# A change to a kernel

A Trainium2 kernel in raw Bass. Each change is traced through the code before it is run; then its result is given, and at the end why.

## The inputs

The reference program's inputs, by name, type and shape:

~~~text
L0_attn_x: float32 [2, 1024, 128]
L0_attn_Wq: float32 [16, 8, 8]
L0_attn_Wk: float32 [16, 8, 8]
L0_attn_Wv: float32 [16, 8, 8]
L0_attn_W_O: float32 [128, 128]
L0_ffn_Wqkv: float32 [6, 128, 3072]
L0_ffn_q_scale: float32 [6, 64]
L0_ffn_k_scale: float32 [6, 64]
L0_ffn_Wo: float32 [6, 1024, 128]
L0_ffn_ln_g: float32 [6, 128]
L0_ffn_ln_b: float32 [6, 128]
L0_ffn_W1: float32 [6, 128, 682]
L0_ffn_b1: float32 [6, 682]
L0_ffn_W2: float32 [6, 341, 128]
L0_ffn_b2: float32 [6, 128]
~~~

## The kernel

This version passes the check below. Parts that the changes do not touch are left out, as marked.

~~~python
from contextlib import ExitStack
import numpy as np
import concourse.bass as bass
from concourse import mybir
F32 = mybir.dt.float32
BF16 = mybir.dt.bfloat16
I32 = mybir.dt.int32
ALU = mybir.AluOpType
ACT = mybir.ActivationFunctionType
AX_X = mybir.AxisListType.X
P = 128
BANK = 512
PAIR = 2 * BANK
# ... lines 14 to 17 left out
A_HEADS = 16
A_DIM = 8
A_SLOT = 32
A_PER_GROUP = P // A_SLOT
A_GROUPS = A_HEADS // A_PER_GROUP
HEADS = 16
HEAD_DIM = 64
HALF = HEAD_DIM // 2
WINDOW = 32
SIM_SCALE = 8.0
INNER = HEADS * HEAD_DIM
CHUNKS = INNER // P
WPT = P // WINDOW
GROUP = 4
def rotary_constants(n):
# ... lines 33 to 41 left out
    tab_c = np.zeros((n, 2, HEAD_DIM), f)
    tab_s = np.zeros((n, 2, HEAD_DIM), f)
# ... lines 44 to 48 left out
def mask_constants():
    i = np.arange(P)
    ident = np.eye(P, dtype=np.float32)
# ... lines 52 to 61 left out
        self.engine, self.passed = engine, {}
    def wait_ge(self, sem, value):
        if value > self.passed.get(sem.name, 0):
            self.passed[sem.name] = value
            self.engine.wait_ge(sem, value)
class Count:
    def __init__(self):
        self.n = 0
    def up(self, by=1):
# ... lines 71 to 83 stand in the diff
    tiles = seq // P
    all_tiles = batches * tiles
    ff = ins["W2"].shape[1]
    ff_rows = [min(P, ff - P * c) for c in range((ff + P - 1) // P)]
    nf = len(ff_rows)
    assert dim == P and ins["Wqkv"].shape[2] == 3 * INNER
# ... lines 90 to 92 left out
    with ExitStack() as ctx:
        def sb(name, shape, dt=F32):
            return ctx.enter_context(nc.sbuf_tensor(name, shape, dt))
        S = {name: ctx.enter_context(nc.semaphore(name)) for name in SEMAPHORES}
        banks = ctx.enter_context(nc.psum_tensor("banks", [P, 4, PAIR], F32))
# ... lines 98 to 100 left out
        def carve(owner, words):
            at = used_words[owner]
            used_words[owner] = at + words
            assert used_words[owner] <= ARENA
            return arena[:, at:at + words]
        ident = sb("ident", [P, P])[:, :]
        MASKS = 3 * P + 4 * WINDOW
        cst_b = sb("cst_b", [P, MASKS], BF16)
        ident_b = cst_b[:, 0:P]
        mask_rows, mask_cols = cst_b[:, P:2 * P], cst_b[:, 2 * P:3 * P]
        win_b = sb("win_b", [P, 2, 8, 2 * WINDOW], BF16)
        base_c, base_s = sb("base_c", [P, tiles, 2, HEAD_DIM]), sb("base_s", [P, tiles, 2, HEAD_DIM])
        X = sb("X", [P, all_tiles, P])
# ... lines 114 to 124 left out
        qk_gain = sb("qk_gain", [P, 2, HEAD_DIM])
        tab_cl, tab_sl = sb("tab_cl", [P, tiles, 2, HEAD_DIM]), sb("tab_sl", [P, tiles, 2, HEAD_DIM])
        ss, rn = sb("ss", [P, 2 * HEADS]), sb("rn", [P, 2 * HEADS])
        mx_t, sm_t, rs_o = sb("mx_t", [P, HEADS]), sb("sm_t", [P, HEADS]), sb("rs_o", [P, HEADS])
# ... lines 129 to 155 stand in the diff
        ya = carve("A", seq).rearrange("p (t d) -> p t d", d=P)
        cat = carve("A", all_tiles * P).rearrange("p (t d) -> p t d", d=P)
        def stack(*shape):
            flat = carve("F", int(np.prod(shape)))
            names = " ".join("abc"[:len(shape)])
            return flat.rearrange(f"p ({names}) -> p {names}", **dict(zip("abc", shape))) if len(shape) > 1 else flat
        PTs = [stack(2 * HEADS, P).rearrange("p (s h) q -> p s h q", s=2) for _ in range(2)]
        xfT = [stack(seq + 1) for b in range(batches)]
        PB, QT = stack(HEADS, 2 * WINDOW), stack(CHUNKS, P)
        xsT = [stack(seq + 1) for b in range(batches)]
# ... lines 166 to 176 left out
        vp_body_in = [ctx.enter_context(nc.semaphore(f"vp_body{i}")) for i in range(3)]
        stack_in = [ctx.enter_context(nc.semaphore(f"stack{i}")) for i in range(RING)]
        rows_in = [ctx.enter_context(nc.semaphore(f"rows{i}")) for i in range(RING)]
        def of_tile(n):
# ... lines 181 to 192 stand in the diff
            return sum(1 for n in range(i, tile_count, 3) if n % tiles)
        last_on, pair_of, before = {}, {}, {}
        turns = Count()
        def place(use, n_pairs, *readers):
            i = turns.n % n_pairs
# ... lines 198 to 233 stand in the diff
        for s in range(steps):
            if s < n_tiles and s % GROUP == 0:
                place(("xsT", s // GROUP), 4, "xs_ready", 2 * (s // GROUP) + 2)
            if 0 <= s - 7 < n_tiles:
                place(("wo", s - 7), 4, "x_attn", s - 7 + 1)
            if 0 <= s - 6 < n_tiles:
                place(("pv", s - 6), 4, "ot", s - 6 + 1)
# ... lines 241 to 264 left out
        def tensor_program(e):
            w = Once(e)
            def pair(*use):
                if before[use]:
                    w.wait_ge(S[before[use][0]], before[use][1])
                return banks[:, pair_of[use], :]
            def a_project(b):
                ps = pair("a_xT", b)
                w.wait_ge(S["ident_in"], 16)
                w.wait_ge(S["x_norm"], (b + 1) * tiles)
                for t in range(tiles):
                    last = e.transpose(ps[:, P * t:P * (t + 1)], X[:, b * tiles + t, :], ident)
                last.then_inc(S["a_xT"], 1)
                for m in range(2):
                    ps = pair("a_proj", b, m)
                    w.wait_ge(S["a_xnT"], b + 1)
                    w.wait_ge(S["wdiag"], 3)
                    for c in range(seq // BANK):
                        last = e.matmul(ps[:, BANK * c:BANK * (c + 1)], w_diag[m], xnT[:, BANK * c:BANK * (c + 1)],
# ... lines 284 to 342 stand in the diff
                w.wait_ge(S["a_acc"], g + 1)
                for t in range(tiles):
                    last = e.transpose(ps[:, P * t:P * (t + 1)], accT[:, P * t:P * (t + 1)], ident)
                last.then_inc(S["a_accT"], 1)
            def a_output(b):
                ps = pair("a_out", b)
                w.wait_ge(S["a_cat"], (b + 1) * A_GROUPS)
                w.wait_ge(S["wout_in"], 16)
                for t in range(tiles):
                    last = e.matmul(ps[:, P * t:P * (t + 1)], cat[:, b * tiles + t, :], w_out_a, start=True, stop=True)
# ... lines 353 to 380 stand in the diff
                if l:
                    w.wait_ge(S["x_ff"], G - batches * halves + 1)
                for k in range(GROUP):
                    last = e.transpose(ps[:, P * k:P * (k + 1)], X[:, b * tiles + half * GROUP + k, :], ident)
                last.then_inc(S["xsT"], 1)
            def project(n):
                l, b, t = of_tile(n)
                for m in range(2):
                    ps = pair("proj", n, m)
                    w.wait_ge(S["qk_in"], 16 * (l + 1))
                    w.wait_ge(S["xs_ready"], 2 * (n // GROUP) + 2)
                    for c in range(2):
                        at = m * INNER + BANK * c
# ... lines 394 to 403 left out
            def score(n):
# ... lines 405 to 424 left out
                for c in range(2):
                    at = 2 * INNER + BANK * c
# ... lines 427 to 462 left out
            def ff_back(G):
# ... lines 464 to 466 left out
                for k in range(GROUP):
                    at = (half * GROUP + k) * P
# ... lines 469 to 476 left out
            def ff_up(G):
                l, b, half = of_group(G)
                for c, n in enumerate(ff_rows):
                    ps = pair("f3", G, c)
                    w.wait_ge(S["xft"], G + 1)
                    for m in range(2):
                        at = m * ff + P * c
# ... lines 484 to 513 left out
        def vector_program(e):
            w = Once(e)
            ln_step, ss_step, mx_step, soft_step, f_step = Count(), Count(), Count(), Count(), Count()
# ... lines 517 to 545 left out
            def a_split(b, m):
                w.wait_ge(S["a_hi"], 2 * b + m + 1)
                w.wait_ge(S["a_lo"], 2 * b + m)
                e.tensor_tensor(rest, banks[:, pair_of["a_proj", b, m], :], parts[:, 0, :], ALU.subtract).then_inc(S["a_rest"], 1)
# ... lines 550 to 570 stand in the diff
                w.wait_ge(S["a_accT"], g + 1)
                w.wait_ge(S["a_cat"], g)
                e.reciprocal(a_sum, psv[:, :, :, A_DIM]).then_inc(S["a_recip"], 1)
                w.wait_ge(S["a_recip"], g + 1)
                e.tensor_tensor(
                    cat[:, b * tiles:(b + 1) * tiles, :].rearrange("p t (g j d) -> p t g j d", j=A_PER_GROUP, d=A_DIM)[:, :, g % A_GROUPS],
                    psv[:, :, :, 0:A_DIM], a_sum.unsqueeze(3).to_broadcast([P, tiles, A_PER_GROUP, A_DIM]),
                    ALU.mult).then_inc(S["a_cat"], 1)
            def a_output(b):
                w.wait_ge(S["a_out"], b + 1)
                w.wait_ge(S["xa_in"], 16 * (b + 1))
                if b:
                    w.wait_ge(S["ya_out"], 16 * b)
                e.tensor_tensor(ya.rearrange("p t d -> p (t d)"), banks[:, pair_of["a_out", b], :],
                                xa.rearrange("p t d -> p (t d)"), ALU.add).then_inc(S["a_y"], 1)
            for b in range(batches):
# ... lines 587 to 594 left out
                e.tensor_scalar(ln_v[:, 0:tiles], mean_var[:, 0:tiles, 1], EPS, None, ALU.add).then_inc(S["ln_step"], ln_step.up())
                ln_rsqrt(tiles, S["ln_step"], ln_step)
                for i in range(tiles):
                    e.tensor_scalar(xb[:, i, :], xb[:, i, :], mean_var[:, i, 0:1], ln_r[:, i:i + 1], ALU.subtract,
                                    ALU.mult).then_inc(S["x_norm"], 1)
                w.wait_ge(S["x_norm"], (b + 1) * tiles)
                if b == 0:
                    w.wait_ge(S["masks_in"], 16)
                    e.tensor_copy(cst_b[:, :], cst[:, 0:MASKS]).then_inc(S["masks_b"], 1)
                    w.wait_ge(S["masks_b"], 1)
                    for m in range(2):
                        at = 3 * P + 2 * WINDOW * m
                        e.tensor_copy(win_b[:, m, :, :], cst_b[:, at:at + 2 * WINDOW].unsqueeze(1).to_broadcast([P, 8, 2 * WINDOW])
                                      ).then_inc(S["masks_b"], 1)
                    for m in range(2):
# ... lines 610 to 630 stand in the diff
            def norms(n):
                w.wait_ge(S["sq"], 2 * n + 2)
                w.wait_ge(S["rn"], n)
                w.wait_ge(S["rc"], 2 * n)
                e.tensor_reduce(ss[:, :], qk_sq.rearrange("p m (h d) -> p (m h) d", d=HEAD_DIM), AX_X, ALU.add).then_inc(S["ss_sum"], 1)
                w.wait_ge(S["ss_sum"], n + 1)
                e.tensor_scalar(ss[:, :], ss[:, :], NORM_FLOOR ** 2, None, ALU.max).then_inc(S["ss_step"], ss_step.up())
                w.wait_ge(S["ss_step"], ss_step.n)
                e.tensor_scalar(rs_h[:, :], ss[:, :].bitcast(I32), 1, None, ALU.logical_shift_right).then_inc(S["ss_step"], ss_step.up())
                w.wait_ge(S["ss_step"], ss_step.n)
                e.tensor_scalar(rn[:, :].bitcast(I32), rs_h[:, :], -1.0, RSQRT_MAGIC, ALU.mult, ALU.add).then_inc(S["seed"], 1)
# ... lines 642 to 645 left out
                    e.tensor_tensor(qk_rot[:, m, :], qk_rot[:, m, :], qk_sw[:, m, :], ALU.add).then_inc(S["rot"], 1)
# ... lines 647 to 665 left out
            def subtract(n):
# ... lines 667 to 674 left out
            def rotate(n):
                l, b, t = of_tile(n)
                raw = qk_raw[n % 2]
# ... lines 678 to 741 left out
            w.wait_ge(S["ya_back"], 16)
            for t0 in range(0, all_tiles, GROUP):
                g = slice(t0, t0 + GROUP)
                w.wait_ge(S["x_ff"], n_groups - (all_tiles - t0) // GROUP + 1)
                e.tensor_tensor(YA[:, g, :], X[:, g, :], YA[:, g, :], ALU.add).then_inc(S["final"], 1)
        def scalar_program(e):
            w = Once(e)
# ... lines 749 to 755 stand in the diff
                w.wait_ge(S["a_proj"], 2 * b + m + 1)
                if m or b:
                    w.wait_ge(S["parts0_out"], 16 * (b + m))
                    w.wait_ge(S["parts1_out"], 16 * b)
                e.copy(parts[:, 0, :], banks[:, pair_of["a_proj", b, m], :]).then_inc(S["a_hi"], 1)
# ... lines 761 to 816 stand in the diff
                l, b, half = of_group(G)
                c0 = half * GROUP * P
                ps = banks[:, pair_of["xsT", G], :]
                w.wait_ge(S["xsT"], G + 1)
                w.wait_ge(S["v_proj"], max(0, GROUP * (G - 2)))
                w.wait_ge(S["proj"], max(0, 2 * GROUP * (G - 2)))
                e.copy(xsT[b][0:64, c0:c0 + GROUP * P], ps[0:64, 0:GROUP * P]).then_inc(S["xs_ready"], 1)
                e.copy(xsT[b][64:P, c0 + 1:c0 + 1 + GROUP * P], ps[64:P, 0:GROUP * P]).then_inc(S["xs_ready"], 1)
            def project(n):
                raw = qk_raw[n % 2]
# ... lines 827 to 900 left out
                    turn(s - 2)
                if s < n_tiles:
                    project(s)
# ... lines 904 to 921 stand in the diff
                w.wait_ge(S["tabs_in"], 32)
                w.wait_ge(S["rc"], 2 * all_tiles * l)
                w.wait_ge(S["sw"], 4 * all_tiles * l)
                e.tensor_tensor(tab_cl[:, :, :, :], base_c[:, :, :, :],
                                qk_gain[:, :, :].unsqueeze(1).to_broadcast([P, tiles, 2, HEAD_DIM]), ALU.mult).then_inc(S["tab_c"], 1)
                for d, o in ((0, HALF), (HALF, 0)):
# ... lines 928 to 938 stand in the diff
                e.memset(xfT[b][HEAD_DIM:P, 0:1], 0.0).then_inc(S["zero_xf"], 1)
                w.wait_ge(S["zero_xf"], b + 1)
            for i, PT in enumerate(PTs):
                e.memset(PT, 0.0).then_inc(S["zero_pt"], 1)
                w.wait_ge(S["zero_pt"], i + 1)
            def norms(n):
                y, v, t = rn[:, :], ss[:, :], rs_g[:, :]
                w.wait_ge(S["seed"], n + 1)
                for i in range(3):
                    e.tensor_tensor(t, y, y, ALU.mult).then_inc(S["newton"], newton.up())
                    w.wait_ge(S["newton"], newton.n)
                    e.tensor_tensor(t, t, v, ALU.mult).then_inc(S["newton"], newton.up())
                    w.wait_ge(S["newton"], newton.n)
                    e.tensor_scalar(t, t, -0.5, 1.5, ALU.mult, ALU.add).then_inc(S["newton"], newton.up())
# ... lines 953 to 959 left out
            def rotate(n):
                l, b, t = of_tile(n)
                raw = qk_raw[n % 2]
# ... lines 963 to 978 left out
                    e.tensor_copy(KT[n % 2][:, :, 0:WINDOW], KT[(n - 1) % 2][:, :, P:P + WINDOW]).then_inc(S["kp"], 1)
# ... lines 980 to 1001 left out
        def sync_program(e):
            w = Once(e)
            def load_layer(l):
# ... lines 1005 to 1011 left out
                for c, n in enumerate(ff_rows):
                    e.dma_start(w_2[s][0:n, c, :], ins["W2"][l, P * c:P * c + n, :]).then_inc(done, 16)
                    for m in range(2):
                        at = m * ff + P * c
# ... lines 1016 to 1021 left out
                w.wait_ge(S["proj"], 2 * all_tiles * l)
                e.dma_start(w_qkv[:, 0:2 * INNER], ins["Wqkv"][l, :, 0:2 * INNER]).then_inc(S["qk_in"], 16)
            def load_v(l):
                w.wait_ge(S["v_proj"], all_tiles * l)
                e.dma_start(w_qkv[:, 2 * INNER:3 * INNER], ins["Wqkv"][l, :, 2 * INNER:3 * INNER]).then_inc(S["v_in"], 16)
            def load_gains(l):
                w.wait_ge(S["tab_s"], 2 * l)
                w.wait_ge(S["tab_c"], l)
                for m, name in enumerate(("q_scale", "k_scale")):
                    e.dma_start(qk_gain[:, m, :], ins[name][l:l + 1, :].to_broadcast([P, HEAD_DIM])).then_inc(S[f"gain{m}_in"], 16)
            def load_stacks(g):
                b = g // A_GROUPS
                for j in range(A_PER_GROUP):
# ... lines 1035 to 1042 stand in the diff
                        rows = slice(ROWS // PARTS * s, ROWS // PARTS * (s + 1))
                        e.dma_start(QS[slot][rows, :], q[:, s:s + 1, :].to_broadcast([A_DIM, PARTS, seq])).then_inc(stack_in[slot], 16)
                    e.dma_start(KS[slot][0:ROWS, :], k.rearrange("d r n -> (d r) n").unsqueeze(0).to_broadcast([PARTS, ROWS // PARTS, seq])
                                ).then_inc(stack_in[slot], 16)
            def store_parts(b):
                for m in range(2):
# ... lines 1049 to 1059 stand in the diff
                e.dma_start(xa, x[b].rearrange("(e t) d -> e t d", t=tiles)).then_inc(S["xa_in"], 16)
                w.wait_ge(S["a_y"], b + 1)
                e.dma_start(scratch[b].rearrange("(e t) d -> e t d", t=tiles), ya).then_inc(S["ya_out"], 16)
            for b in range(batches):
                e.dma_start(X[:, b * tiles:(b + 1) * tiles, :], x[b].rearrange("(t p) d -> p t d", p=P)
                            ).then_inc(S["x_in" if b == 0 else "x_in1"], 16)
            e.dma_start(ident, consts[:, 0:P]).then_inc(S["ident_in"], 16)
            e.dma_start(cst, consts).then_inc(S["masks_in"], 16)
            for m, name in enumerate(("Wq", "Wk", "Wv")):
                e.dma_start(w_rows[m], ins[name].rearrange("h d e -> (h d) e")).then_inc(S["wa_in"], 16)
            e.dma_start(w_out_a, ins["W_O"]).then_inc(S["wout_in"], 16)
            w.wait_ge(S["ones_set"], 1)
            for slot in range(RING):
                e.dma_start(KS[slot][ROWS:ROWS + PARTS, :], ones_b[0:PARTS, :]).then_inc(S["ones_out"], 16)
            store_parts(0)
            for g in range(3):
                load_stacks(g)
            for tab, src in ((base_c, ins["tab_c"]), (base_s, ins["tab_s"])):
                e.dma_start(tab[:, :, :, :], src.rearrange("(t p) m d -> p t m d", p=P)).then_inc(S["tabs_in"], 16)
            load_layer(0)
            load_layer(1)
# ... lines 1081 to 1099 stand in the diff
                if t:
                    w.wait_ge(S["v_ready"], n)
                    e.dma_start(Vp[n % 3][0:WINDOW, :], V[(n - 1) % 3][P - WINDOW:P, :]).then_inc(vp_head_in[n % 3], 16)
                w.wait_ge(S["v_ready"], n + 1)
                e.dma_start(Vp[n % 3][WINDOW:P, :], V[n % 3][0:P - WINDOW, :]).then_inc(vp_body_in[n % 3], 16)
            w.wait_ge(S["ya_out"], 16 * batches)
# ... lines 1106 to 1118 left out
            w.wait_ge(S["ss_sum"], n_tiles)
# ... lines 1120 to 1125 left out
            w.wait_ge(S["out_done"], 16 * all_tiles // GROUP)
# ... lines 1127 to 1136 left out
def kernel(**inputs):
# ... lines 1138 to 1140 left out
    arrays = {short: np.ascontiguousarray(inputs[name]) for name, short in NAMES.items()}
    shape = arrays["x"].shape
    arrays["consts"] = mask_constants()
    arrays["tab_c"], arrays["tab_s"] = rotary_constants(shape[1])
    ins = {n: nc.dram_tensor(n, a.shape, mybir.dt.from_np(a.dtype), kind="ExternalInput").ap() for n, a in arrays.items()}
# ... lines 1146 to 1151 stand in the diff
~~~

## The check

Each version is built for the chip and then run in the instruction-level simulator with its race detector on. The run must end, and the outputs must be finite and agree with the reference within bounds. A version can fail by a data race, a semaphore race, a deadlock, NaN or inf, wrong values, a read of memory that it has not written, or a refusal by the build. The simulator fills memory that was never written with NaN and refuses most reads of bytes that still belong to an earlier tile. The race detector takes semaphore waits and drains, with what follows from them, as order. Queue order serves between TensorE's matmuls and transposes, except in the row-tile case below; on another engine it does not order a compute instruction's write after an earlier compute instruction's read, whatever the distance. It also counts as data races, when nothing orders them, two engines on one PSUM bank and 32-partition quadrant, reads included; two matmuls from different row tiles of one tiling mode into one bank and quadrant; and two Pool instructions in which different Q7 cores both read or both write the same 16 partitions, the cores being counted from each operand's start partition. A wait on an engine's compute instruction covers its earlier compute instructions. Most reads of SBUF or PSUM bytes last written under another tensor's name are refused, padding included.

## Change 1, to the kernel above

~~~diff
--- before.py
+++ after.py
@@ -71,13 +71,13 @@
         self.n += by
         return by
 SEMAPHORES = """x_in x_in1 ident_in masks_in wa_in wout_in tabs_in w0_in w1_in qk_in v_in gain0_in gain1_in ones_out
-parts0_out parts1_out xa_in ya_out ya_back out_done
-ln_step x_norm masks_b wdiag ones_set a_xT a_xnT a_proj a_hi a_rest a_mid a_lo a_vproj a_va a_va_ones
-a_sc a_max a_mT a_mhi a_mrest a_mmid a_mlo a_wsc a_exp a_gather a_acc a_accT a_recip a_cat a_out a_y
-tab_c tab_s w_zero zero_pt zero_xs zero_xf xsT xs_ready proj raw sq ss_sum ss_step seed newton rn qn sw rc rot tk tq kt_ready qt_ready kp
+parts0_out parts1_out xa_in rows_out ya_out ya_back out_done
+ln_step x_norm masks_b wdiag ones_set a_xT a_xnT a_proj a_hi a_rest a_mid a_lo a_vproj a_va va_set
+a_sc a_max a_mstep a_mlo a_mT a_mrows a_wsc a_exp a_gather a_acc a_accT a_recip a_cat a_out a_y
+tab_c tab_s zero_pt zero_xs zero_xf xsT xs_ready proj raw sq ss_sum ss_step seed newton rn qn sw rc rot tk tq kt_ready qt_ready kp
 sc mx sub v_proj v_ready vp_first ex soft bt pt pv ot wo x_attn
 f_xT xf_ready f_T f_step xf_norm f_nT xft h gel u f_out x_add x_ff final""".split()
-def build(nc, ins, out, scratch, parts_dram):
+def build(nc, ins, out, scratch, parts_dram, rows_dram):
     x, consts = ins["x"], ins["consts"]
     batches, seq, dim = x.shape
     layers = ins["Wqkv"].shape[0]
@@ -129,27 +129,37 @@
         PARTS = 3
         ROWS = A_DIM * PARTS * PARTS
         RING = 3 * A_PER_GROUP
-        LEAD = tiles * A_PER_GROUP + 13
         a_groups = batches * A_GROUPS
-        per_group = tiles * A_PER_GROUP
-        items = a_groups * per_group
+        MAX_UNITS, WEIGH_UNITS = [], []
+        for t in range(tiles):
+            n = seq - P * t
+            per_unit = 1 if n > BANK else 2 if n > BANK // 2 else 4
+            for j in range(0, A_PER_GROUP, per_unit):
+                MAX_UNITS.append((tiles - 1 - t, j, per_unit))
+                WEIGH_UNITS.append((t, j, per_unit))
+        UNITS = len(WEIGH_UNITS)
+        last_unit = [max(u for u in range(UNITS) if WEIGH_UNITS[u][0] == t) for t in range(tiles)]
+        units = a_groups * UNITS
+        LEAD = UNITS + 8
+        MAXIMA_AT, TAIL = 2, 10
         QS = [carve("A", seq // 2).bitcast(BF16) for _ in range(RING)]
         KS = [carve("A", seq // 2).bitcast(BF16) for _ in range(RING)]
         cst = carve("A", MASKS + A_HEADS * A_DIM)
         own_head = cst[:, MASKS:].rearrange("p (h d) -> p h d", d=A_DIM)
-        w_diag = [carve("A", P) for m in range(2)]
-        w_pad = carve("A", A_HEADS * A_SLOT).rearrange("p (h d) -> p h d", d=A_SLOT)
+        w_diag = [carve("A", P) for m in range(3)]
         xnT = carve("A", seq)
         parts = carve("A", PARTS * seq // 2).bitcast(BF16).rearrange("p (s n) -> p s n", s=PARTS)
         rest = carve("A", seq)
         m_neg = [carve("A", tiles * A_PER_GROUP).rearrange("p (t j) -> p t j", j=A_PER_GROUP) for _ in range(2)]
-        m_parts = [carve("A", PARTS * seq // 2).bitcast(BF16).rearrange("p (s n) -> p s n", s=PARTS) for _ in range(2)]
-        m_rest = carve("A", seq)
+        M_ROWS = A_PER_GROUP * PARTS * tiles
+        m_parts = [carve("A", M_ROWS // 2).bitcast(BF16).rearrange("p (j s t) -> p j s t", j=A_PER_GROUP, s=PARTS) for _ in range(2)]
+        m_rows = [carve("A", P // 2).bitcast(BF16) for _ in range(2)]
+        m_rest = carve("A", tiles * A_PER_GROUP).rearrange("p (j t) -> p j t", j=A_PER_GROUP)
         ones_b = carve("A", seq // 2).bitcast(BF16)
         w_rows = [carve("A", A_DIM) for _ in range(3)]
         w_out_a = carve("A", P)
         VA = carve("A", tiles * A_HEADS * A_SLOT).rearrange("p (t h d) -> p t h d", h=A_HEADS, d=A_SLOT)
-        pt_ring = [carve("A", seq) for _ in range(4)]
+        pt_ring = [carve("A", A_PER_GROUP * seq).rearrange("p (j q) -> p j q", j=A_PER_GROUP) for _ in range(2)]
         accT = carve("A", seq)
         a_sum = carve("A", tiles * A_PER_GROUP).rearrange("p (t j) -> p t j", j=A_PER_GROUP)
         xa = carve("A", seq).rearrange("p (t d) -> p t d", d=P)
@@ -181,12 +191,12 @@
             return n // all_tiles, n // tiles % batches, n % tiles
         def of_group(G):
             return G // (batches * halves), G // halves % batches, G % halves
-        def max_item(k):
-            r = k % per_group
-            return k // per_group, tiles - 1 - r // A_PER_GROUP, r % A_PER_GROUP
-        def weigh_item(k):
-            r = k % per_group
-            return k // per_group, r // A_PER_GROUP, r % A_PER_GROUP
+        def unit_of(u, table):
+            t, j, many = table[u % UNITS]
+            return u // UNITS, t, j, many, PAIR // many
+        def quad_at(s):
+            s -= 2
+            return [(s // UNITS, t) for t in range(tiles) if s >= 0 and s < units and s % UNITS == last_unit[t]]
         def slot_of(g, j):
             return (g * A_PER_GROUP + j) % RING
         def heads_loaded(tile_count, i):
@@ -198,36 +208,33 @@
             turns.up()
             pair_of[use], before[use] = i, last_on.get(i)
             last_on[i] = readers
-        for b in range(batches):
-            if b == 0:
-                place(("a_xT", b), 3, "a_xnT", b + 1)
-                for m in range(2):
-                    place(("a_proj", b, m), 3, "a_rest", 2 * b + m + 1)
-                for t in range(tiles):
-                    place(("a_vproj", b, t), 3, "a_va", b * tiles + t + 1)
-        for s in range(-LEAD, items):
+        place(("a_xT", 0), 3, "a_xnT", 1)
+        for m in range(2):
+            place(("a_proj", 0, m), 3, "a_rest", m + 1)
+        place(("a_vproj", 0), 3, "a_va", 1)
+        for s in range(-LEAD, units + TAIL):
             k = s + LEAD
-            if k < items:
+            if k < units:
                 place(("a_sc", k), 3, "a_max", k + 1)
-                if k % per_group == per_group - 1:
-                    g = k // per_group
-                    place(("a_mT", g), 3, "a_mrest", g + 1)
-                    if g % A_GROUPS == A_GROUPS - 3 and g // A_GROUPS + 1 < batches:
-                        b = g // A_GROUPS + 1
-                        place(("a_xT", b), 3, "a_xnT", b + 1)
-                        for m in range(2):
-                            place(("a_proj", b, m), 3, "a_rest", 2 * b + m + 1)
-            if s >= 0:
+            g, at = divmod(k - MAXIMA_AT, UNITS)
+            if at == UNITS - 1 and 0 <= g < a_groups:
+                place(("a_mT", g), 3, "a_mrows", g + 1)
+                if g % A_GROUPS == A_GROUPS - 3 and g // A_GROUPS + 1 < batches:
+                    b = g // A_GROUPS + 1
+                    place(("a_xT", b), 3, "a_xnT", b + 1)
+                    for m in range(2):
+                        place(("a_proj", b, m), 3, "a_rest", 2 * b + m + 1)
+            if 0 <= s < units:
                 place(("a_wsc", s), 3, "a_exp", s + 1)
-                if s % per_group == per_group - 1:
-                    g = s // per_group
+            g, at = s // UNITS - 1, s % UNITS
+            if g >= 0:
+                b = g // A_GROUPS
+                if at == 2 and g % A_GROUPS == A_GROUPS - 1 and b + 1 < batches:
+                    place(("a_vproj", b + 1), 3, "a_va", b + 2)
+                if at == 4:
                     place(("a_accT", g), 3, "a_cat", g + 1)
-                    if g % A_GROUPS == A_GROUPS - 1:
-                        b = g // A_GROUPS
-                        place(("a_out", b), 3, "a_y", b + 1)
-                        if b + 1 < batches:
-                            for t in range(tiles):
-                                place(("a_vproj", b + 1, t), 3, "a_va", (b + 1) * tiles + t + 1)
+                if at == 8 and g % A_GROUPS == A_GROUPS - 1:
+                    place(("a_out", b), 3, "a_y", b + 1)
         last_on[3] = ("a_acc", a_groups)
         turns.n = 0
         steps = n_tiles + 7 + 5
@@ -284,59 +291,59 @@
                                         start=True, stop=True)
                     last.then_inc(S["a_proj"], 1)
             def a_project_v(b):
+                ps = pair("a_vproj", b)
+                w.wait_ge(S["a_xnT"], b + 1)
                 for t in range(tiles):
-                    ps = pair("a_vproj", b, t)
-                    w.wait_ge(S["a_xnT"], b + 1)
-                    e.matmul(ps[:, 0:BANK], xnT[:, P * t:P * (t + 1)], w_pad.rearrange("p h d -> p (h d)"),
-                             start=True, stop=True).then_inc(S["a_vproj"], 1)
+                    last = e.matmul(ps[:, P * t:P * (t + 1)], xnT[:, P * t:P * (t + 1)], w_diag[2], start=True, stop=True)
+                last.then_inc(S["a_vproj"], 1)
             def a_scores(k):
-                g, qt, j = max_item(k)
+                g, qt, j0, many, apart = unit_of(k, MAX_UNITS)
                 n = P * (qt + 1)
-                slot = slot_of(g, j)
                 ps = pair("a_sc", k)
                 w.wait_ge(S["masks_b"], 1)
-                w.wait_ge(stack_in[slot], 64 * (g // 3 + 1))
-                for c in range((n + BANK - 1) // BANK):
-                    end = min(n, BANK * (c + 1))
-                    e.matmul(ps[:, BANK * c:end], QS[slot][0:ROWS, P * qt:P * (qt + 1)], KS[slot][0:ROWS, BANK * c:end],
-                             start=True, stop=True)
-                e.matmul(ps[:, n - P:n], ident_b, mask_rows, start=False, stop=True,
-                         skip_group_check=True).then_inc(S["a_sc"], 1)
+                for i in range(many):
+                    slot, at = slot_of(g, j0 + i), apart * i
+                    w.wait_ge(stack_in[slot], 64 * (g // 3 + 1))
+                    for c in range((n + BANK - 1) // BANK):
+                        end = min(n, BANK * (c + 1))
+                        e.matmul(ps[:, at + BANK * c:at + end], QS[slot][0:ROWS, P * qt:P * (qt + 1)],
+                                 KS[slot][0:ROWS, BANK * c:end], start=True, stop=True)
+                    last = e.matmul(ps[:, at + n - P:at + n], ident_b, mask_rows, start=False, stop=True, skip_group_check=True)
+                last.then_inc(S["a_sc"], 1)
             def a_maxima_out(g):
                 ps = pair("a_mT", g)
-                w.wait_ge(S["a_max"], (g + 1) * per_group)
-                for t in range(tiles):
-                    last = e.transpose(ps[0:A_PER_GROUP, P * t:P * (t + 1)], m_neg[g % 2][:, t, :], ident)
-                last.then_inc(S["a_mT"], 1)
+                w.wait_ge(S["a_mlo"], g + 1)
+                e.matmul(ps[0:M_ROWS, 0:P], m_parts[g % 2].rearrange("p j s t -> p (j s t)"), ident_b,
+                         start=True, stop=True).then_inc(S["a_mT"], 1)
             def a_weigh(s):
-                g, kt, j = weigh_item(s)
-                q0 = P * kt
-                slot = slot_of(g, j)
+                g, kt, j0, many, apart = unit_of(s, WEIGH_UNITS)
+                q0, n = P * kt, seq - P * kt
                 ps = pair("a_wsc", s)
-                w.wait_ge(rows_in[slot], 48 * (g // 3 + 1))
                 w.wait_ge(S["ones_out"], 16 * RING)
+                for i in range(many):
+                    slot, at = slot_of(g, j0 + i), apart * i
+                    w.wait_ge(rows_in[slot], 16 * (g // 3 + 1))
+                    for c in range((n + BANK - 1) // BANK):
+                        end = min(n, BANK * (c + 1))
+                        e.matmul(ps[:, at + BANK * c:at + end], KS[slot][0:ROWS + PARTS, q0:q0 + P],
+                                 QS[slot][0:ROWS + PARTS, q0 + BANK * c:q0 + end], start=True, stop=True)
+                    last = e.matmul(ps[:, at:at + P], ident_b, mask_cols, start=False, stop=True, skip_group_check=True)
+                last.then_inc(S["a_wsc"], 1)
+            def a_gather(g, kt):
+                q0, quad = P * kt, g * tiles + kt
+                w.wait_ge(S["a_va"], g // A_GROUPS + 1)
+                w.wait_ge(S["va_set"], 2)
+                w.wait_ge(S["a_exp"], g * UNITS + last_unit[kt] + 1)
+                if kt == 0 and g:
+                    w.wait_ge(S["a_acc"], g)
                 for c in range(seq // BANK):
                     if q0 < BANK * (c + 1):
                         s0 = max(q0, BANK * c)
-                        last = e.matmul(ps[:, s0:BANK * (c + 1)], KS[slot][0:ROWS + PARTS, P * kt:P * (kt + 1)],
-                                        QS[slot][0:ROWS + PARTS, s0:BANK * (c + 1)], start=True, stop=True)
-                        if s0 == q0:
-                            last = e.matmul(ps[:, q0:q0 + P], ident_b, mask_cols, start=False, stop=True,
+                        for j in range(A_PER_GROUP):
+                            h = g % A_GROUPS * A_PER_GROUP + j
+                            last = e.matmul(banks[A_SLOT * j:A_SLOT * (j + 1), 3, s0:BANK * (c + 1)], VA[:, kt, h, :],
+                                            pt_ring[quad % 2][:, j, s0 - q0:BANK * (c + 1) - q0], start=kt == 0, stop=True,
                                             skip_group_check=True)
-                last.then_inc(S["a_wsc"], 1)
-            def a_gather(s):
-                g, kt, j = weigh_item(s)
-                h = g % A_GROUPS * A_PER_GROUP + j
-                q0 = P * kt
-                if s % per_group == 0 and g:
-                    w.wait_ge(S["a_acc"], g)
-                w.wait_ge(S["a_va_ones"], g // A_GROUPS + 1)
-                w.wait_ge(S["a_exp"], s + 1)
-                for c in range(seq // BANK):
-                    if q0 < BANK * (c + 1):
-                        s0 = max(q0, BANK * c)
-                        last = e.matmul(banks[A_SLOT * j:A_SLOT * (j + 1), 3, s0:BANK * (c + 1)], VA[:, kt, h, :],
-                                        pt_ring[s % 4][:, s0:BANK * (c + 1)], start=kt == 0, stop=True, skip_group_check=True)
                 last.then_inc(S["a_gather"], 1)
             def a_group_out(g):
                 ps = pair("a_accT", g)
@@ -353,28 +360,28 @@
                 last.then_inc(S["a_out"], 1)
             a_project(0)
             a_project_v(0)
-            for s in range(-LEAD, items):
+            for s in range(-LEAD, units + TAIL):
                 k = s + LEAD
-                if k < items:
+                if k < units:
                     a_scores(k)
-                    if k % per_group == per_group - 1:
-                        g = k // per_group
-                        a_maxima_out(g)
-                        if g % A_GROUPS == A_GROUPS - 3 and g // A_GROUPS + 1 < batches:
-                            a_project(g // A_GROUPS + 1)
-                if s >= 0:
+                g, at = divmod(k - MAXIMA_AT, UNITS)
+                if at == UNITS - 1 and 0 <= g < a_groups:
+                    a_maxima_out(g)
+                    if g % A_GROUPS == A_GROUPS - 3 and g // A_GROUPS + 1 < batches:
+                        a_project(g // A_GROUPS + 1)
+                if 0 <= s < units:
                     a_weigh(s)
-                    if s % per_group >= 2:
-                        a_gather(s - 2)
-                    if s % per_group == per_group - 1:
-                        a_gather(s - 1)
-                        a_gather(s)
-                        g = s // per_group
+                for of, kt in quad_at(s):
+                    a_gather(of, kt)
+                g, at = s // UNITS - 1, s % UNITS
+                if g >= 0:
+                    b = g // A_GROUPS
+                    if at == 2 and g % A_GROUPS == A_GROUPS - 1 and b + 1 < batches:
+                        a_project_v(b + 1)
+                    if at == 4:
                         a_group_out(g)
-                        if g % A_GROUPS == A_GROUPS - 1:
-                            a_output(g // A_GROUPS)
-                            if g // A_GROUPS + 1 < batches:
-                                a_project_v(g // A_GROUPS + 1)
+                    if at == 8 and g % A_GROUPS == A_GROUPS - 1:
+                        a_output(b)
             def shift_in(G):
                 l, b, half = of_group(G)
                 ps = pair("xsT", G)
@@ -550,21 +557,27 @@
                 w.wait_ge(S["a_mid"], 2 * b + m + 1)
                 e.tensor_tensor(parts[:, 2, :], rest, parts[:, 1, :], ALU.subtract).then_inc(S["a_lo"], 1)
             def a_maximum(k):
-                g, qt, j = max_item(k)
+                g, qt, j0, many, apart = unit_of(k, MAX_UNITS)
                 n = P * (qt + 1)
                 w.wait_ge(S["a_sc"], k + 1)
-                if k % per_group == 0 and g >= 2:
-                    w.wait_ge(S["a_mT"], g - 1)
-                e.tensor_reduce(m_neg[g % 2][:, qt, j:j + 1], banks[:, pair_of["a_sc", k], 0:n], AX_X, ALU.max,
-                                negate=True).then_inc(S["a_max"], 1)
+                if g >= 2:
+                    w.wait_ge(S["a_mlo"], g - 1)
+                e.tensor_reduce(m_neg[g % 2][:, qt, j0:j0 + many],
+                                banks[:, pair_of["a_sc", k], :].rearrange("p (j n) -> p j n", j=many)[:, :, 0:n],
+                                AX_X, ALU.max, negate=True).then_inc(S["a_max"], 1)
             def a_maxima_split(g):
-                four = slice(0, A_PER_GROUP)
+                m = m_neg[g % 2].rearrange("p t j -> p j t")
                 mp = m_parts[g % 2]
-                w.wait_ge(S["a_mhi"], g + 1)
+                w.wait_ge(S["a_max"], (g + 1) * UNITS)
+                w.wait_ge(S["a_mT"], max(0, g - 1))
+                e.tensor_copy(mp[:, :, 0, :], m).then_inc(S["a_mstep"], 1)
+                w.wait_ge(S["a_mstep"], 3 * g + 1)
                 w.wait_ge(S["a_mlo"], g)
-                e.tensor_tensor(m_rest[four], banks[four, pair_of["a_mT", g], :], mp[four, 0, :], ALU.subtract).then_inc(S["a_mrest"], 1)
-                w.wait_ge(S["a_mmid"], g + 1)
-                e.tensor_tensor(mp[four, 2, :], m_rest[four], mp[four, 1, :], ALU.subtract).then_inc(S["a_mlo"], 1)
+                e.tensor_tensor(m_rest, m, mp[:, :, 0, :], ALU.subtract).then_inc(S["a_mstep"], 1)
+                w.wait_ge(S["a_mstep"], 3 * g + 2)
+                e.tensor_copy(mp[:, :, 1, :], m_rest).then_inc(S["a_mstep"], 1)
+                w.wait_ge(S["a_mstep"], 3 * g + 3)
+                e.tensor_tensor(mp[:, :, 2, :], m_rest, mp[:, :, 1, :], ALU.subtract).then_inc(S["a_mlo"], 1)
             def a_group_cat(g):
                 b = g // A_GROUPS
                 psv = banks[:, pair_of["a_accT", g], :].rearrange("p (t j c) -> p t j c", j=A_PER_GROUP, c=A_SLOT)
@@ -610,21 +623,21 @@
                         if m:
                             w.wait_ge(S["parts0_out"], 16)
                         a_split(0, m)
-            for s in range(-LEAD, items):
+            for s in range(-LEAD, units + TAIL):
                 k = s + LEAD
-                if k < items:
+                if k < units:
                     a_maximum(k)
-                    if k % per_group == per_group - 1:
-                        g = k // per_group
-                        a_maxima_split(g)
-                        if g % A_GROUPS == A_GROUPS - 3 and g // A_GROUPS + 1 < batches:
-                            b = g // A_GROUPS + 1
-                            for m in range(2):
-                                a_split(b, m)
-                if s >= 0 and s % per_group == per_group - 1:
-                    g = s // per_group
-                    a_group_cat(g)
-                    if g % A_GROUPS == A_GROUPS - 1:
+                    if k % UNITS == UNITS - 1:
+                        a_maxima_split(k // UNITS)
+                g, at = divmod(k - MAXIMA_AT, UNITS)
+                if at == UNITS - 1 and 0 <= g < a_groups and g % A_GROUPS == A_GROUPS - 3 and g // A_GROUPS + 1 < batches:
+                    for m in range(2):
+                        a_split(g // A_GROUPS + 1, m)
+                g, at = s // UNITS - 1, s % UNITS
+                if g >= 0:
+                    if at == 5:
+                        a_group_cat(g)
+                    if at == 9 and g % A_GROUPS == A_GROUPS - 1:
                         a_output(g // A_GROUPS)
             w.wait_ge(S["ya_out"], 16 * batches)
             w.wait_ge(S["a_y"], batches)
@@ -749,7 +762,7 @@
             def a_copy_x(b):
                 w.wait_ge(S["a_xT"], b + 1)
                 if b:
-                    w.wait_ge(S["a_vproj"], b * tiles)
+                    w.wait_ge(S["a_vproj"], b)
                     w.wait_ge(S["a_proj"], 2 * b)
                 e.copy(xnT, banks[:, pair_of["a_xT", b], :]).then_inc(S["a_xnT"], 1)
             def a_split(b, m):
@@ -761,56 +774,49 @@
                 w.wait_ge(S["a_rest"], 2 * b + m + 1)
                 e.copy(parts[:, 1, :], rest).then_inc(S["a_mid"], 1)
             def a_copy_v(b):
-                for t in range(tiles):
-                    w.wait_ge(S["a_vproj"], b * tiles + t + 1)
-                    if b:
-                        w.wait_ge(S["a_gather"], b * A_GROUPS * per_group)
-                        w.wait_ge(S["a_va_ones"], b)
-                    e.copy(VA[:, t, :, :].rearrange("p h d -> p (h d)"), banks[:, pair_of["a_vproj", b, t], 0:BANK]
-                           ).then_inc(S["a_va"], 1)
-            def a_maxima_split(g):
-                four = slice(0, A_PER_GROUP)
-                mp = m_parts[g % 2]
+                w.wait_ge(S["a_vproj"], b + 1)
+                w.wait_ge(S["va_set"], 2)
+                w.wait_ge(S["a_gather"], b * A_GROUPS * tiles)
+                e.copy(VA[:, :, :, 0:A_DIM], banks[:, pair_of["a_vproj", b], :].rearrange("p (t h d) -> p t h d", t=tiles, d=A_DIM)
+                       ).then_inc(S["a_va"], 1)
+            def a_maxima_rows(g):
                 w.wait_ge(S["a_mT"], g + 1)
                 if g >= 2:
-                    for j in range(A_PER_GROUP):
-                        w.wait_ge(rows_in[slot_of(g - 2, j)], 48 * ((g - 2) // 3 + 1))
-                e.copy(mp[four, 0, :], banks[four, pair_of["a_mT", g], :]).then_inc(S["a_mhi"], 1)
-                w.wait_ge(S["a_mrest"], g + 1)
-                e.copy(mp[four, 1, :], m_rest[four]).then_inc(S["a_mmid"], 1)
+                    w.wait_ge(S["rows_out"], 16 * (g - 1))
+                e.copy(m_rows[g % 2][0:M_ROWS, :], banks[0:M_ROWS, pair_of["a_mT", g], 0:P]).then_inc(S["a_mrows"], 1)
             def a_exp(s):
-                g, kt, j = weigh_item(s)
-                q0 = P * kt
+                g, kt, j0, many, apart = unit_of(s, WEIGH_UNITS)
+                n, quad = seq - P * kt, g * tiles + kt
                 w.wait_ge(S["a_wsc"], s + 1)
-                if s >= 4:
-                    w.wait_ge(S["a_gather"], s - 3)
-                e.activation(pt_ring[s % 4][:, q0:seq], banks[:, pair_of["a_wsc", s], q0:seq], ACT.Exp,
+                w.wait_ge(S["a_gather"], max(0, quad - 1))
+                e.activation(pt_ring[quad % 2][:, j0:j0 + many, 0:n],
+                             banks[:, pair_of["a_wsc", s], :].rearrange("p (j n) -> p j n", j=many)[:, :, 0:n], ACT.Exp,
                              scale=float(A_DIM) ** -0.5).then_inc(S["a_exp"], 1)
             def a_copy_sums(g):
-                w.wait_ge(S["a_gather"], (g + 1) * per_group)
+                w.wait_ge(S["a_gather"], (g + 1) * tiles)
                 w.wait_ge(S["a_accT"], g)
                 e.copy(accT, banks[:, 3, :]).then_inc(S["a_acc"], 1)
             a_copy_x(0)
             for m in range(2):
                 a_split(0, m)
             a_copy_v(0)
-            for s in range(-LEAD, items):
-                k = s + LEAD
-                if k < items and k % per_group == per_group - 1:
-                    g = k // per_group
-                    a_maxima_split(g)
+            for s in range(-LEAD, units + TAIL):
+                g, at = divmod(s + LEAD - MAXIMA_AT, UNITS)
+                if at == UNITS - 1 and 0 <= g < a_groups:
+                    a_maxima_rows(g)
                     if g % A_GROUPS == A_GROUPS - 3 and g // A_GROUPS + 1 < batches:
                         b = g // A_GROUPS + 1
                         a_copy_x(b)
                         for m in range(2):
                             a_split(b, m)
-                if s >= 0:
+                if 0 <= s < units:
                     a_exp(s)
-                    if s % per_group == per_group - 1:
-                        g = s // per_group
+                g, at = s // UNITS - 1, s % UNITS
+                if g >= 0:
+                    if at == 2:
                         a_copy_sums(g)
-                        if g % A_GROUPS == A_GROUPS - 1 and g // A_GROUPS + 1 < batches:
-                            a_copy_v(g // A_GROUPS + 1)
+                    if at == 3 and g % A_GROUPS == A_GROUPS - 1 and g // A_GROUPS + 1 < batches:
+                        a_copy_v(g // A_GROUPS + 1)
             w.wait_ge(S["ya_out"], 16 * batches)
             w.wait_ge(S["zero_xs"], batches)
             def shift_in(G):
@@ -904,18 +910,16 @@
         def gpsimd_program(e):
             w = Once(e)
             newton = Count()
-            e.memset(w_pad, 0.0).then_inc(S["w_zero"], 1)
-            w.wait_ge(S["w_zero"], 1)
+            e.memset(VA, 0.0).then_inc(S["va_set"], 1)
+            w.wait_ge(S["va_set"], 1)
+            e.memset(VA[:, :, :, A_DIM:A_DIM + 1], 1.0).then_inc(S["va_set"], 1)
+            w.wait_ge(S["va_set"], 2)
             w.wait_ge(S["wa_in"], 48)
             w.wait_ge(S["masks_in"], 16)
             for m in range(3):
-                dst = w_pad[:, :, 0:A_DIM] if m == 2 else w_diag[m].rearrange("p (h d) -> p h d", d=A_DIM)
-                e.tensor_tensor(dst, w_rows[m].unsqueeze(1).to_broadcast([P, A_HEADS, A_DIM]), own_head, ALU.mult
+                e.tensor_tensor(w_diag[m].rearrange("p (h d) -> p h d", d=A_DIM), w_rows[m].unsqueeze(1).to_broadcast([P, A_HEADS, A_DIM]), own_head, ALU.mult
                                 ).then_inc(S["wdiag"], 1)
             e.memset(ones_b[0:PARTS, :], 1.0).then_inc(S["ones_set"], 1)
-            def a_ones(b):
-                w.wait_ge(S["a_va"], (b + 1) * tiles)
-                e.memset(VA[:, :, :, A_DIM:A_DIM + 1], 1.0).then_inc(S["a_va_ones"], 1)
             def load_tables(l):
                 w.wait_ge(S["gain0_in"], 16 * (l + 1))
                 w.wait_ge(S["gain1_in"], 16 * (l + 1))
@@ -928,11 +932,9 @@
                     e.tensor_tensor(tab_sl[:, :, :, d:d + HALF], base_s[:, :, :, d:d + HALF],
                                     qk_gain[:, :, o:o + HALF].unsqueeze(1).to_broadcast([P, tiles, 2, HALF]), ALU.mult
                                     ).then_inc(S["tab_s"], 1)
-            a_ones(0)
             load_tables(0)
-            for b in range(1, batches):
-                a_ones(b)
             w.wait_ge(S["ya_out"], 16 * batches)
+            w.wait_ge(S["tab_s"], 2)
             for b in range(batches):
                 e.memset(xsT[b][HEAD_DIM:P, 0:1], 0.0).then_inc(S["zero_xs"], 1)
                 w.wait_ge(S["zero_xs"], b + 1)
@@ -1035,8 +1037,7 @@
                     h = g % A_GROUPS * A_PER_GROUP + j
                     slot = slot_of(g, j)
                     q, k = (parts_dram[b, m, A_DIM * h:A_DIM * (h + 1), :, :] for m in range(2))
-                    if g >= 3:
-                        w.wait_ge(S["a_wsc"], (g - 3) * per_group + (tiles - 1) * A_PER_GROUP + j + 1)
+                    w.wait_ge(S["a_wsc"], max(0, (g - 2) * UNITS))
                     w.wait_ge(S["parts0_out"], 16 * (b + 1))
                     w.wait_ge(S["parts1_out"], 16 * (b + 1))
                     for s in range(PARTS):
@@ -1049,11 +1050,15 @@
                     w.wait_ge(S["a_lo"], 2 * b + m + 1)
                     e.dma_start(parts_dram[b, m], parts).then_inc(S[f"parts{m}_out"], 16)
             def store_rows(g):
-                w.wait_ge(S["a_mlo"], g + 1)
+                w.wait_ge(S["a_mrows"], g + 1)
+                e.dma_start(rows_dram[g], m_rows[g % 2][0:M_ROWS, :]).then_inc(S["rows_out"], 16)
+            def load_rows(g):
+                w.wait_ge(S["rows_out"], 16 * (g + 1))
                 for j in range(A_PER_GROUP):
                     slot = slot_of(g, j)
-                    for s in range(PARTS):
-                        e.dma_start(QS[slot][ROWS + s:ROWS + s + 1, :], m_parts[g % 2][j:j + 1, s, :]).then_inc(rows_in[slot], 16)
+                    e.dma_start(QS[slot][ROWS:ROWS + PARTS, :],
+                                rows_dram[g, j * PARTS * tiles:(j + 1) * PARTS * tiles, :].rearrange("(s t) q -> s (t q)", t=tiles)
+                                ).then_inc(rows_in[slot], 16)
             def a_output(b):
                 if b:
                     w.wait_ge(S["a_y"], b)
@@ -1081,19 +1086,19 @@
             load_qk(0)
             load_v(0)
             load_gains(0)
-            for s in range(-LEAD, items):
-                k = s + LEAD
-                if k < items and k % per_group == per_group - 1:
-                    g = k // per_group
+            for s in range(-LEAD, units + TAIL):
+                g, at = divmod(s + LEAD - MAXIMA_AT, UNITS)
+                if at == UNITS - 1 and 0 <= g < a_groups:
                     store_rows(g)
+                    load_rows(g)
                     if g % A_GROUPS == A_GROUPS - 3 and g // A_GROUPS + 1 < batches:
                         store_parts(g // A_GROUPS + 1)
-                if s >= 0 and s % per_group == per_group - 1:
-                    g = s // per_group
-                    if g % A_GROUPS == A_GROUPS - 1:
+                g, at = s // UNITS - 1, s % UNITS
+                if g >= 0:
+                    if at == 0 and g + 3 < a_groups:
+                        load_stacks(g + 3)
+                    if at == 9 and g % A_GROUPS == A_GROUPS - 1:
                         a_output(g // A_GROUPS)
-                    if g + 3 < a_groups:
-                        load_stacks(g + 3)
             def values_shifted(n):
                 l, b, t = of_tile(n)
                 w.wait_ge(S["pv"], max(0, n - 2))
@@ -1146,6 +1151,7 @@
     out = nc.dram_tensor("out", shape, F32, kind="ExternalOutput").ap()
     scratch = nc.dram_tensor("scratch", shape, F32, kind="Internal").ap()
     parts_dram = nc.dram_tensor("parts_dram", [shape[0], 2, P, 3, shape[1]], BF16, kind="Internal").ap()
-    build(nc, ins, out, scratch, parts_dram)
+    rows_dram = nc.dram_tensor("rows_dram", [shape[0] * A_GROUPS, 3 * shape[1] * A_PER_GROUP // P, P], BF16, kind="Internal").ap()
+    build(nc, ins, out, scratch, parts_dram, rows_dram)
     result = run_bass_kernel_spmd(nc, [arrays], core_ids=[0])
     return result.results[0]["out"]
~~~

### Trace

1. Hunks in order.
- Semaphores: `rows_out`, `va_set`, `a_mstep`, `a_mrows` are added and five names dropped; `build` gains `rows_dram`.
- Layout: heads are packed into units, `w_diag` gets a third entry, `w_pad` goes, `m_parts` and `m_rest` shrink, `m_rows` is new, and `pt_ring` becomes 2 x [4, seq].
- Helpers: `unit_of`, `quad_at`.
- `place`: new order over PSUM pairs 0 to 2.
- TensorE: `a_project_v`, `a_scores`, `a_maxima_out`, `a_weigh`, `a_gather` and the loop.
- VectorE: `a_maximum`, `a_maxima_split`, the loop.
- ScalarE: `a_copy_v`, `a_maxima_rows`, `a_exp`, the loop.
- Pool: VA is preset, `a_ones` removed, a `tab_s` wait added.
- Sync: `load_stacks`, `store_rows`, `load_rows`, the loop.

2. Numbers. `e.copy(accT, banks[:, 3, :])` fixes seq at 1024, so tiles = 8. Tiles 0 to 3 give 4 units each, tiles 4 and 5 give 2 each, tiles 6 and 7 one each. UNITS = 22, `last_unit` = 3, 7, 11, 15, 17, 19, 20, 21, and LEAD = 30. Two batches, taken as the example, give 8 groups and 176 units.

3. Space in arena words. Removed: 512 (`w_pad`), 3072 (`m_parts`), 1024 (`m_rest`). Added: 128 (`w_diag`), 96, 128, 32 and 4096 (`pt_ring`). The net is -128, so the A side shrinks and cannot break the assertion.

4. Do packed heads cross banks or lose accumulation? many = 2 puts heads at 0 and 512, with n at most 512; many = 4 puts them at 0, 256, 512, 768, with n at most 256. In each bank head 0 gets its `start=True` matmul and its mask, and only then does head 1 start. By the Trainium skill's PSUM page a first matmul clears bits, not data, so head 0's finished sum stays. With many = 1, the mask at `n - P:n` or `at:at + P` lies in one bank and falls on bits its own chunk set.

5. Does `place` match TensorE's order? Both go a_sc, a_mT, a_xT and two a_proj, a_wsc, a_vproj (at 2), a_accT (at 4), a_out (at 8). For g = 0, mT falls at k = 23, s = -7; for g = 7 at k = 177, s = 147, still in the loop. Last a_accT is s = 180, a_out s = 184, vector `a_output` s = 185 = units + TAIL - 1. No use is missing.

6. Maxima. `a_maxima_split(g)` waits `a_max` for all 22(g+1); its three `a_mstep` increments are awaited at 3g+1, 3g+2, 3g+3. `m_neg[g % 2]` is rewritten after `a_mlo` g-1, past both its readers. `m_parts[g % 2]` waits `a_mT` g-1, and `m_rest` waits `a_mlo` g. Each reuse is covered.

7. Transposed rows. `m_parts` [128, 96] as lhsT against `ident_b` gives out[(j s t), q], 96 by 128 in one bank, exact for bf16. `m_rows` takes 96 by 128 after `rows_out` 16(g-1) frees its slot. `load_rows` takes 24 rows per head, as 3 by (8 x 128) = [3, 1024], matching the QS rows 72 to 74. `rows_dram` has 96 rows per group. The values land on the right queries.

8. Can `load_rows(g)` overwrite rows that `a_weigh` of g-3 still reads? It has no such wait itself. On the same queue, though, `load_stacks(g)` came earlier, at s = 22(g-2), with `w.wait_ge(S["a_wsc"], max(0, (g - 2) * UNITS))`. For g = 3 that is 22, all of group 0. It orders this DMA also.

9. Semaphore counts under DMA. `rows_out` is awaited in full before the next store. `rows_in[slot]` gets 16 per use, and groups g and g+3 share a slot, so 16*(g//3+1) is right; the later increment follows `a_wsc`, which follows the earlier wait. `stack_in` keeps its four DMAs, 64 in all. No partial count from another transfer can satisfy these.

10. Probability ring. `a_exp` waits `a_gather` quad-1, which is the completed gather of quad-2, the last reader of that slot. `a_gather` waits `a_exp` at g*22 + last_unit + 1. Columns `s0 - q0` onward match data stored from column 0. A cycle? Unit 21 (kt 7) needs kt 5's gather, issued in step 21 after `a_weigh(21)` and needing only exp 19. Unit 22 needs kt 6's gather in step 22, needing exp 20. TensorE's pair waits before those gathers name an exp of an earlier step, so the order can always advance.

11. Bank 3. The last gather of g is at s = 22g + 23, `a_copy_sums(g)` at 22g + 24 waits for 8(g+1) gathers, and kt 0 of the next group at 22g + 27 waits `a_acc`. `start=kt == 0` runs once per bank and 32-partition quadrant, so later kt accumulate there. ScalarE and TensorE never overlap in this pair.

12. VA. Pool zeroes it, waits `va_set` 1, sets column 8 and reaches 2. ScalarE and TensorE both wait for 2. Columns 9 to 31 are therefore zero, not NaN. Batch 1's copy, at s = 91, waits for 32 gathers, finished by step 89; group 4's first gather at 93 waits `a_va` 2. `w_diag[2]` is covered by `wdiag` 3 in `a_project`. The copy is [P, 8, 16, 8] on both sides.

13. Batch 1 projection at k = 45: TensorE's a_proj waits ScalarE's `a_copy_x`; ScalarE's second split waits `parts0_out` 32; sync reaches `store_parts(1)` after `rows_out` 32, and VectorE's split follows `a_maximum(45)`. All sit in this step and depend only on issued work. The vproj pair's later user, sc at step 92, waits for the copy of step 91, which is reachable.

14. Group output: accT at 4, cat at 5, out at 8, final add at 9. Sync's `a_output(0)` at s = 97 blocks until VectorE's step 97; the next rows are due at s = 103, so no cycle forms.

15. Removed waits and arena reuse. `a_va_ones` is replaced by `va_set`. Phase F starts behind `ya_out`, which follows a_y, a_out, a_cat, a_acc and every gather. Pool's own early writes finish under `tab_s` 2, before its zeroing of xsT. Uses of dropped names in omitted lines cannot be checked.

16. Operand legality: TensorE's output of 96 partitions starts at 0, GpSimd touches no PSUM, the PSUM reads on VectorE have one tensor input, and all narrow outputs go to SBUF.

17. No fault was found. The riskiest access is the row DMA into QS with no direct reader wait; the earlier `a_wsc` wait in `load_stacks` closes it. The forecast is a pass, with residual risk in the dense cross-engine schedule.

Verdict before the run: it passes the check (chance of passing: 88 in 100).

### Result

The version passed the check. It also gave the right result on a Trainium2 chip.

## Why change 1 passed

A near version failed with a data race:

~~~text
RaceCondition: Serialization hazard (Pool instruction with Q7 core 4 writing SBUF partitions 64-79 then Pool instruction with Q7 core 0 writing SBUF partitions 64-79): the earlier instruction is Pool instruction #14 and engine Pool is only synchronized with Pool instructions through #11 when the current instruction issues; two Q7 cores both reading, or both writing, the same 16 SBUF partitions at the same time can corrupt data and hang the Pool engine (seen on trn2 hardware). Make the Pool engine wait for the earlier instruction's completion before it issues the current one.
Earlier instruction:
[cut]
~~~

From that version to this one:

~~~diff
--- before.py
+++ after.py
@@ -935,4 +935,5 @@
             load_tables(0)
             w.wait_ge(S["ya_out"], 16 * batches)
+            w.wait_ge(S["tab_s"], 2)
             for b in range(batches):
                 e.memset(xsT[b][HEAD_DIM:P, 0:1], 0.0).then_inc(S["zero_xs"], 1)
~~~

The easiest break was on Pool, after `load_tables(0)`. Its last three instructions write all 128 partitions, so core 4 writes 64-79. The next memset, `xsT[b][HEAD_DIM:P, 0:1]`, starts at partition 64. Cores are counted from the operand's start, so core 0 writes 64-79 there. The rule comes from the check and the message: different Q7 cores writing the same 16 partitions need a completion wait between the instructions.

The near version had only `w.wait_ge(S["ya_out"], 16 * batches)`. That chain reaches Pool through `va_set`, `wdiag` and `ones_set`. The last of these is the `ones_b` memset, likely #11. One `tab_c` and two `tab_s` multiplies follow, so #14 is likely the second `tab_s` multiply, matching "only synchronized with Pool instructions through #11". `w.wait_ge(S["tab_s"], 2)` waits for that multiply and covers its predecessors.

In the passing kernel, for two or more batches, `a_ones(b)` came after `load_tables(0)`. TensorE's gathers waited on its `a_va_ones`, so `ya_out` implied the table writes were complete. The change removed that memset, and the new wait replaces its cover. The later xsT and xfT memsets each have their own wait.

The trace in hindsight. The forecast was right. Step 15 names the deciding line, "finish under `tab_s` 2, before its zeroing of xsT", but files it under arena reuse. It does not name the shifted Q7 cores or the cover `a_ones` gave; step 17 ranks the row DMA as riskiest instead.

Step 10 is false in "TensorE's pair waits before those gathers name an exp of an earlier step": at step 21 the score's pair wait names an exp, but the weigh's names `a_max`, for the score of step 20. Its no-deadlock conclusion stands.

The other counts recount correctly: 22 units, net -128 words, steps 180, 184 and 185. Step 15 left dropped names in omitted lines open; the successful run settles that.

To carry over. When a change removes a Pool instruction whose completion other engines awaited, check which earlier Pool writes that wait also covered. Then check whether a later Pool operand starting at another partition puts different Q7 cores on the same 16 partitions.
